# A change to a kernel

A Trainium2 kernel in Tile for eight cores. Each change is traced through the code before it is run; then its result is given, and at the end why.

## The inputs

From the reference program:

~~~python
kernel_name = 'mk_decoder_postln_d1_seqx_r8_faa8b7'
~~~

The reference program's inputs, by name, type and shape, before any split over the cores:

~~~text
x: bfloat16 [8, 256, 128]
ctx_1024: bfloat16 [8, 256, 128]
L0_attn_ln_w: bfloat16 [128]
L0_attn_ln_b: bfloat16 [128]
L0_attn_W_in: bfloat16 [128, 580]
L0_attn_dt_bias: bfloat16 [4]
L0_attn_A_log: bfloat16 [4]
L0_attn_D: bfloat16 [4]
L0_attn_rms_w: bfloat16 [256]
L0_attn_W_out: bfloat16 [256, 128]
L0_xattn_Wq: bfloat16 [128, 128]
L0_xattn_bq: bfloat16 [128]
L0_xattn_Wk: bfloat16 [128, 128]
L0_xattn_bk: bfloat16 [128]
L0_xattn_Wv: bfloat16 [128, 128]
L0_xattn_bv: bfloat16 [128]
L0_xattn_Wo: bfloat16 [128, 128]
L0_xattn_bo: bfloat16 [128]
L0_ffn_gate_kernel: bfloat16 [128, 8]
L0_ffn_w0: bfloat16 [8, 128, 512]
L0_ffn_w1: bfloat16 [8, 128, 512]
L0_ffn_wo: bfloat16 [8, 512, 128]
~~~

## The kernel

This version passes the check below.

~~~python
import numpy as np
import ml_dtypes
from concourse import bass, mybir
F32 = mybir.dt.float32
BF16 = mybir.dt.bfloat16
AF = mybir.ActivationFunctionType
ALU = mybir.AluOpType
PSUM = bass.MemoryType.PSUM
def input_shard_spec():
    return {
        "x": (("core_a", "core_b", "hbm"), None, None),
        "ctx_1024": (("core_a", "core_b", "hbm"), None, None),
    }
C_ID, C_SL, C_U, C_NG, C_HM, C_HB, C_TB, C_TC, C_END = 0, 128, 256, 384, 512, 516, 532, 788, 1044
def _consts():
    c = np.zeros((128, C_END), np.float32)
    i = np.arange(128)
    c[:, C_ID:C_ID + 128] = np.eye(128)
    c[:, C_SL:C_SL + 128] = i[:, None] > i[None, :]
    c[:, C_U:C_U + 128] = i[:, None] <= i[None, :]
    c[:, C_NG:C_NG + 128] = -30000.0 * (i[:, None] > i[None, :])
    t = np.arange(256, dtype=np.float32)
    inv = (1.0 / 10000.0 ** (np.arange(0, 16, 2, dtype=np.float32) / 16.0)).astype(np.float32)
    ang = t[None, :] * inv[:, None]
    cos = np.ones((32, 256), np.float32)
    sin = np.zeros((32, 256), np.float32)
    cos[0:16:2] = np.cos(ang)
    cos[1:16:2] = np.cos(ang)
    sin[0:16:2] = -np.sin(ang)
    sin[1:16:2] = np.sin(ang)
    c[:, C_TB:C_TB + 256] = 0.5 * np.concatenate([cos, sin, cos, sin], 0)
    c[:, C_TC:C_TC + 256] = 0.5 * np.concatenate([cos, cos, sin, sin], 0)
    for j in range(4):
        c[:, C_HM + j] = ((i // 8) % 4) == j
    c[:, C_HB:C_HB + 16] = (i[:, None] // 8) == np.arange(16)[None, :]
    return c.astype(ml_dtypes.bfloat16)
def kernel(tc, ins, outs):
    nc = tc.nc
    V, S, G, T, SP = nc.vector, nc.scalar, nc.gpsimd, nc.tensor, nc.sync
    out = outs[0]
    ctab = nc.inline_tensor(_consts(), name="ktab")
    with tc.sbuf_pool(name="sb", bufs=1) as sb:
        def st(shape, dt, name):
            return sb.tile(shape, dt, name=name)
        _ms = tc.manual_schedule()
        _ms.__enter__()
        x_sb = st([128, 2, 128], BF16, "x_sb")
        cst = st([128, C_END], BF16, "cst")
        WX = st([128, 580], BF16, "WX")
        lnw = st([128, 1], BF16, "lnw")
        lnb = st([128, 1], BF16, "lnb")
        brow = st([128, 260], BF16, "brow")
        e0 = st([128, 128], BF16, "e0")
        alog = st([128, 4], BF16, "alog")
        dsk = st([128, 4], BF16, "dsk")
        ctx = st([128, 2, 128], BF16, "ctx")
        wr = st([128, 4, 128], BF16, "wr")
        bq = st([128, 1], BF16, "bq")
        bk = st([128, 1], BF16, "bk")
        boc = st([128, 1], BF16, "boc")
        rmsw = st([128, 2], BF16, "rmsw")
        wout = st([128, 2, 128], BF16, "wout")
        gate = st([128, 8], BF16, "gate")
        w0 = st([128, 8, 512], BF16, "w0")
        w1 = st([128, 8, 512], BF16, "w1")
        wo = st([128, 8, 4, 128], BF16, "wo")
        def col(v):
            return v[:].rearrange("(p a) -> p a", a=1)
        def row(v):
            return v[:].rearrange("(a p) -> a p", a=1)
        V.memset(brow[:], 0.0)
        SP.dma_start(out=x_sb[:], in_=ins["x"][0].rearrange("(t p) d -> p t d", p=128))
        S.dma_start(out=WX[:], in_=ins["L0_attn_W_in"][:, :])
        SP.dma_start(out=cst[:, 0:C_TB], in_=ctab[:, 0:C_TB])
        S.dma_start(out=alog[:], in_=ins["L0_attn_A_log"][:].partition_broadcast(128))
        SP.dma_start(out=lnw[:], in_=col(ins["L0_attn_ln_w"]))
        S.dma_start(out=lnb[:], in_=col(ins["L0_attn_ln_b"]))
        SP.dma_start(out=brow[0:1, 0:4], in_=row(ins["L0_attn_dt_bias"]))
        SP.dma_start(out=cst[:, C_TB:], in_=ctab[:, C_TB:])
        SP.dma_start(out=dsk[:], in_=ins["L0_attn_D"][:].partition_broadcast(128))
        SP.dma_start(out=ctx[:], in_=ins["ctx_1024"][0].rearrange("(t p) d -> p t d", p=128))
        for i, nm in enumerate(("Wk", "Wv", "Wq", "Wo")):
            SP.dma_start(out=wr[:, i, :], in_=ins["L0_xattn_" + nm][:, :])
        SP.dma_start(out=wout[:], in_=ins["L0_attn_W_out"][:, :].rearrange("(c p) d -> p c d", p=128))
        SP.dma_start(out=rmsw[:], in_=ins["L0_attn_rms_w"][:].rearrange("(c p) -> p c", p=128))
        SP.dma_start(out=bk[:], in_=col(ins["L0_xattn_bk"]))
        SP.dma_start(out=brow[0:1, 4:132], in_=row(ins["L0_xattn_bv"]))
        SP.dma_start(out=bq[:], in_=col(ins["L0_xattn_bq"]))
        SP.dma_start(out=gate[:], in_=ins["L0_ffn_gate_kernel"][:, :])
        SP.dma_start(out=brow[0:1, 132:260], in_=row(ins["L0_xattn_bo"]))
        SP.dma_start(out=boc[:], in_=col(ins["L0_xattn_bo"]))
        for q in range(4):
            e2 = slice(2 * q, 2 * q + 2)
            SP.dma_start(out=w0[:, e2, :], in_=ins["L0_ffn_w0"][e2].rearrange("e d f -> d e f"))
            SP.dma_start(out=w1[:, e2, :], in_=ins["L0_ffn_w1"][e2].rearrange("e d f -> d e f"))
            SP.dma_start(out=wo[:, e2], in_=ins["L0_ffn_wo"][e2].rearrange("e (p c) d -> p e c d", p=128))
        ident = cst[:, C_ID:C_ID + 128]
        SLm = cst[:, C_SL:C_SL + 128]
        Um = cst[:, C_U:C_U + 128]
        NGm = cst[:, C_NG:C_NG + 128]
        ones = st([128, 128], BF16, "ones")
        V.memset(ones[:], 1.0)
        wz = st([128, 512], BF16, "wz")
        V.memset(wz[:], 0.0)
        nhalf = st([128, 2], F32, "nhalf")
        V.memset(nhalf[:], -0.5)
        ebase = st([128, 4], F32, "ebase")
        V.memset(ebase[:], float(np.float32(np.e)))
        V.memset(e0[:], 0.0)
        V.memset(e0[0:1, :], 1.0)
        mean1 = st([128, 128], BF16, "mean1")
        V.memset(mean1[:], 1.0 / 128)
        Vt = st([128, 2, 16, 9], BF16, "Vt")
        V.memset(Vt[:], 1.0)
        warm = st([128, 4], F32, "warm")
        S.activation(out=warm[:, 0:1], in_=nhalf[:, 0:1], func=AF.Softplus)
        def powh(dst, src):
            G.tensor_tensor(out=dst, in0=src, in1=nhalf[:, 0:dst.shape[1]], op=ALU.pow)
        bsts = {}
        def ln_a(src, eps, nm):
            bst = st([128, 6], F32, nm + "_st")
            mv = st([128, 2], F32, nm + "_mv")
            rs = st([128, 1], F32, nm + "_rs")
            V.bn_stats(out=bst[:], in_=src)
            V.bn_aggr(out=mv[:], in_=bst[:])
            V.tensor_scalar(out=rs[:], in0=mv[:, 1:2], scalar1=eps, scalar2=None, op0=ALU.add)
            powh(rs[:], rs[:])
            return mv, rs
        def norm(dst, src, mv, rs):
            V.tensor_scalar(out=dst, in0=src, scalar1=mv[:, 0:1], scalar2=rs[:], op0=ALU.subtract, op1=ALU.mult)
        OT = st([128, 2, 128], BF16, "OT")
        QT = st([128, 2, 128], BF16, "QT")
        Kx = st([128, 4, 256], BF16, "Kx")
        x1b = st([128, 2, 128], BF16, "x1b")
        y1 = st([128, 2, 128], F32, "y1")
        wT = st([128, 4, 128], BF16, "wT")
        Gc = st([128, 8], F32, "Gc")
        Gcb = st([128, 8], BF16, "Gcb")
        WG = st([128, 8], BF16, "WG")
        lgx = st([128, 2, 8], F32, "lgx")
        y1T = st([128, 2, 128], F32, "y1T")
        mv2, rs2 = [None, None], [None, None]
        isq8 = float(1.0 / np.sqrt(np.float32(8.0)))
        with tc.psum_pool(name="pP", bufs=1) as pP, tc.sbuf_pool(name="mw", bufs=4) as mw:
            pools = {}
            pAm = tc.psum_pool(name="pA", bufs=1)
            pools["a"] = pAm.__enter__()
            def ps(bank, shape, dt=F32, name="p"):
                return (pools["a"] if bank in "ABCD" else pP).tile(shape, dt, tag="bank" + bank, name=name)
            hTp = ps("A", [128, 256], BF16, "hTp")
            dtp = ps("B", [128, 2, 4], F32, "dtp")
            bcp = ps("C", [128, 2, 256], F32, "bcp")
            xp = ps("D", [128, 2, 256], F32, "xp")
            zp = ps("E", [128, 2, 256], F32, "zp")
            sg = [None, None, ps("F", [128, 4, 128], F32, "sg2")]
            def pe_warm(bank, n):
                w_ = ps(bank, [128, 512], F32, "wup")
                for _ in range(n):
                    T.matmul(w_[:], lhsT=ones[:], rhs=wz[:], start=True, stop=True)
            pe_warm("H", 8)
            bst = st([128, 2, 6], F32, "l1_st")
            mv1 = st([128, 2, 2], F32, "l1_mv")
            rs1 = st([128, 2], F32, "l1_rs")
            for t in range(2):
                V.bn_stats(out=bst[:, t, :], in_=x_sb[:, t, :])
            for t in range(2):
                V.bn_aggr(out=mv1[:, t, :], in_=bst[:, t, :])
            V.tensor_scalar(out=rs1[:], in0=mv1[:, :, 1], scalar1=1e-6, scalar2=None, op0=ALU.add)
            powh(rs1[:], rs1[:])
            aneg = st([128, 4], F32, "aneg")
            G.tensor_tensor(out=aneg[:], in0=ebase[:], in1=alog[:], op=ALU.pow)
            b_lhs = st([128, 2, 128], BF16, "b_lhs")
            for i in range(2):
                wsl = WX[:, 512 + 32 * i:544 + 32 * i]
                pr = wsl.rearrange("p (a b) -> p a b", b=2)
                if i == 0:
                    dst = b_lhs[:, 0, :].rearrange("p (r s k) -> p s r k", r=2, s=2)
                else:
                    dst = b_lhs[:, 1, :].rearrange("p (s r k) -> p s r k", r=2, s=2)
                V.tensor_copy(out=dst[:, 0], in_=wsl.unsqueeze(1).to_broadcast([128, 2, 32]))
                dsw = dst[:, 1].rearrange("p r (a b) -> p r a b", b=2)
                for b in range(2):
                    V.tensor_copy(out=dsw[:, :, :, b], in_=pr[:, :, 1 - b].unsqueeze(1).to_broadcast([128, 2, 16]))
            x2x = st([128, 2, 128], F32, "x2x")
            S.activation(out=x2x[:], in_=x_sb[:], func=AF.Copy, scale=2.0)
            xn = st([128, 2, 128], BF16, "xn")
            hT = st([128, 256], BF16, "hT")
            for t in range(2):
                V.tensor_scalar(out=xn[:, t, :], in0=x_sb[:, t, :], scalar1=mv1[:, t, 0:1], scalar2=rs1[:, t:t + 1],
                                op0=ALU.subtract, op1=ALU.mult)
                T.transpose(hTp[:, t * 128:(t + 1) * 128], xn[:, t, :], ident)
            V.tensor_scalar(out=hT[:], in0=hTp[:], scalar1=lnw[:], scalar2=lnb[:], op0=ALU.mult, op1=ALU.add)
            sg[0] = ps("A", [128, 4, 128], F32, "sg0")
            for t in range(2):
                T.matmul(dtp[:, t, :], lhsT=hT[:, t * 128:(t + 1) * 128], rhs=WX[:, 576:580], start=True, stop=False)
                T.matmul(dtp[:, t, :], lhsT=e0[:], rhs=brow[:, 0:4], start=False, stop=True)
            for i in range(2):
                T.matmul(bcp[:, i, :], lhsT=b_lhs[:, i, :], rhs=hT[:], start=True, stop=True)
            for t in range(2):
                T.matmul(xp[:, t, :], lhsT=hT[:, t * 128:(t + 1) * 128], rhs=WX[:, 256:512], start=True, stop=True)
            for c in range(2):
                T.matmul(zp[:, c, :], lhsT=WX[:, c * 128:(c + 1) * 128], rhs=hT[:], start=True, stop=True)
            dt = st([128, 2, 4], F32, "dt")
            S.activation(out=dt[:], in_=dtp[:], func=AF.Softplus)
            S.activation(out=warm[:, 1:2], in_=nhalf[:, 0:1], func=AF.Exp)
            sg[1] = ps("B", [128, 4, 128], F32, "sg1")
            ab = st([128, 2, 4], BF16, "ab")
            V.scalar_tensor_tensor(out=ab[:], in0=dt[:], scalar=-1.0, in1=aneg[:].unsqueeze(1).to_broadcast([128, 2, 4]),
                                   op0=ALU.mult, op1=ALU.mult)
            AU = st([128, 2, 4, 128], BF16, "AU")
            for t in range(2):
                V.tensor_tensor(out=AU[:, t], in0=Um.unsqueeze(1).to_broadcast([128, 4, 128]),
                                in1=ab[:, t, :].unsqueeze(2).to_broadcast([128, 4, 128]), op=ALU.mult)
            dth = st([128, 2, 4], F32, "dth")
            V.tensor_scalar(out=dth[:], in0=dt[:], scalar1=0.5, scalar2=None, op0=ALU.mult)
            idD = st([128, 4, 128], BF16, "idD")
            dskf = st([128, 4], F32, "dskf")
            G.tensor_scalar(out=dskf[:], in0=dsk[:], scalar1=0.5, scalar2=None, op0=ALU.mult)
            for h in range(4):
                G.tensor_scalar(out=idD[:, h, :], in0=ident, scalar1=dskf[:, h:h + 1], scalar2=None, op0=ALU.mult)
            woutw = st([128, 2, 128], BF16, "woutw")
            for c in range(2):
                G.tensor_scalar(out=woutw[:, c, :], in0=wout[:, c, :], scalar1=rmsw[:, c:c + 1], scalar2=16.0,
                                op0=ALU.mult, op1=ALU.mult)
            hmf = st([128, 4], F32, "hmf")
            bkm = st([128, 4], F32, "bkm")
            G.tensor_copy(out=hmf[:], in_=cst[:, C_HM:C_HM + 4])
            G.tensor_scalar(out=bkm[:], in0=hmf[:], scalar1=bk[:], scalar2=None, op0=ALU.mult)
            identf = st([128, 128], F32, "identf")
            G.tensor_copy(out=identf[:], in_=ident)
            for i in range(2):
                T.matmul(sg[i][:], lhsT=ident, rhs=NGm.unsqueeze(1).to_broadcast([128, 4, 128]), start=True, stop=False)
                T.matmul(sg[i][:], lhsT=SLm, rhs=AU[:, i], start=False, stop=True)
            tb = st([128, 2, 256], BF16, "tb")
            S.activation(out=tb[:], in_=bcp[:], func=AF.Tanh, scale=0.5)
            PBC = st([128, 2, 256], BF16, "PBC")
            V.scalar_tensor_tensor(out=PBC[:], in0=tb[:], scalar=1.0, in1=bcp[:], op0=ALU.add, op1=ALU.mult)
            V.tensor_tensor(out=PBC[:], in0=PBC[:], in1=cst[:, C_TB:C_TB + 512].rearrange("p (a b) -> p a b", a=2), op=ALU.mult)
            gp = ps("C", [128, 3, 128], F32, "gp")
            T.matmul(gp[:, 0, :], lhsT=PBC[:, 0, 0:128], rhs=PBC[:, 1, 0:128], start=True, stop=True)
            T.matmul(gp[:, 1, :], lhsT=PBC[:, 0, 128:256], rhs=PBC[:, 1, 128:256], start=True, stop=True)
            T.matmul(gp[:, 2, :], lhsT=PBC[:, 0, 0:128], rhs=PBC[:, 1, 128:256], start=True, stop=True)
            T.matmul(sg[2][:], lhsT=SLm, rhs=ab[:, 0, :].unsqueeze(2).to_broadcast([128, 4, 128]), start=True, stop=False)
            T.matmul(sg[2][:], lhsT=ones[:], rhs=AU[:, 1], start=False, stop=True)
            pe_warm("A", 2)
            tx = st([128, 2, 256], BF16, "tx")
            tz = st([128, 2, 256], BF16, "tz")
            sz = st([128, 2, 256], BF16, "sz")
            Px = st([128, 2, 256], BF16, "Px")
            Xc = st([128, 2, 256], BF16, "Xc")
            L = st([128, 3, 4, 128], BF16, "L")
            M = st([128, 3, 4, 128], BF16, "M")
            gs = st([128, 2, 128], BF16, "gs")
            S.activation(out=L[:, 0], in_=sg[0][:], func=AF.Exp)
            S.activation(out=tx[:], in_=xp[:], func=AF.Tanh, scale=0.5)
            S.activation(out=tz[:], in_=zp[:], func=AF.Tanh, scale=0.5)
            S.activation(out=L[:, 1], in_=sg[1][:], func=AF.Exp)
            def mkP(t):
                V.scalar_tensor_tensor(out=Px[:, t], in0=tx[:, t], scalar=1.0, in1=xp[:, t], op0=ALU.add, op1=ALU.mult)
                G.tensor_tensor(out=Xc[:, t].rearrange("p (h d) -> p h d", h=4), in0=Px[:, t].rearrange("p (h d) -> p h d", h=4),
                                in1=dth[:, t, :].unsqueeze(2).to_broadcast([128, 4, 64]), op=ALU.mult)
            def mkM(i):
                g_ = gp[:, 0, :] if i == 0 else gs[:, i - 1, :]
                V.tensor_tensor(out=M[:, i], in0=L[:, i], in1=g_.unsqueeze(1).to_broadcast([128, 4, 128]), op=ALU.mult)
            def mkz(t):
                s_ = slice(t * 128, t * 128 + 128)
                V.scalar_tensor_tensor(out=sz[:, :, s_], in0=tz[:, :, s_], scalar=1.0, in1=zp[:, :, s_], op0=ALU.add, op1=ALU.mult)
            mkP(0)
            mkM(0)
            S.copy(out=gs[:], in_=gp[:, 1:3, :])
            S.activation(out=L[:, 2], in_=sg[2][:], func=AF.Exp)
            mkz(0)
            mkP(1)
            wTp = ps("G", [128, 4, 128], BF16, "wTp")
            for i in range(4):
                T.transpose(wTp[:, i, :], wr[:, i, :], ident)
            S.copy(out=wT[:], in_=wTp[:])
            yz = st([128, 2, 2, 128], BF16, "yz")
            sq = st([128, 2, 2, 128], BF16, "sq")
            x1T = st([128, 2, 128], BF16, "x1T")
            yp, op_, ss_, rr = [None] * 2, [None] * 2, [None] * 2, [None] * 2
            def ystage(lt):
                yp[lt] = ps("AF"[lt], [128, 2, 128], F32, f"yp{lt}")
                for h in range(4):
                    dst = yp[lt][64 * (h % 2):64 * (h % 2) + 64, h // 2, :]
                    hs = slice(h * 64, h * 64 + 64)
                    T.matmul(dst, lhsT=Px[:, lt, hs], rhs=idD[:, h, :], start=True, stop=False)
                    if lt == 0:
                        T.matmul(dst, lhsT=Xc[:, 0, hs], rhs=M[:, 0, h, :], start=False, stop=True)
                    else:
                        T.matmul(dst, lhsT=Xc[:, 1, hs], rhs=M[:, 1, h, :], start=False, stop=False)
                        T.matmul(dst, lhsT=Xc[:, 0, hs], rhs=M[:, 2, h, :], start=False, stop=True)
            def yzstage(lt):
                V.tensor_tensor(out=yz[:, lt], in0=sz[:, :, lt * 128:(lt + 1) * 128], in1=yp[lt][:], op=ALU.mult)
                V.tensor_tensor(out=sq[:, lt], in0=yz[:, lt], in1=yz[:, lt], op=ALU.mult)
                ss_[lt] = ps("CA"[lt], [128, 1], F32, f"ss{lt}")
                op_[lt] = ps("BG"[lt], [128, 128], F32, f"op{lt}")
                for c in range(2):
                    T.matmul(ss_[lt][:], lhsT=sq[:, lt, c, :], rhs=ones[:, 0:1], start=(c == 0), stop=(c == 1))
                for c in range(2):
                    T.matmul(op_[lt][:, 0:128], lhsT=yz[:, lt, c, :], rhs=woutw[:, c, :], start=(c == 0), stop=(c == 1))
            def rms(lt):
                rr[lt] = st([128, 1], F32, f"rr{lt}")
                V.tensor_scalar(out=rr[lt][:], in0=ss_[lt][:], scalar1=4e-6 * 256, scalar2=None, op0=ALU.add)
                powh(rr[lt][:], rr[lt][:])
            def y1stage(lt):
                V.scalar_tensor_tensor(out=y1[:, lt, :], in0=op_[lt][:, 0:128], scalar=rr[lt][:], in1=x2x[:, lt, :],
                                       op0=ALU.mult, op1=ALU.add)
            def ln2(lt):
                mv2[lt], rs2[lt] = ln_a(y1[:, lt, :], 1e-5, f"l2{lt}")
            def x1norm(lt):
                norm(x1b[:, lt, :], y1[:, lt, :], mv2[lt], rs2[lt])
            def x1stage(lt):
                x1Tp = ps("AF"[lt], [128, 128], BF16, f"x1Tp{lt}")
                T.transpose(x1Tp[:], x1b[:, lt, :], ident)
                V.tensor_copy(out=x1T[:, lt], in_=x1Tp[:])
            def qstage(lt):
                qp = ps("BG"[lt], [128, 128], F32, f"qp{lt}")
                T.matmul(qp[:], lhsT=wT[:, 2, :], rhs=x1T[:, lt], start=True, stop=True)
                V.tensor_scalar(out=QT[:, lt], in0=qp[:], scalar1=bq[:], scalar2=None, op0=ALU.add)
            ystage(0)
            cTp = ps("H", [128, 256], BF16, "cTp")
            cT = st([128, 256], BF16, "cT")
            for t in range(2):
                T.transpose(cTp[:, t * 128:(t + 1) * 128], ctx[:, t, :], ident)
            S.copy(out=cT[:], in_=cTp[:])
            yzstage(0)
            mkM(1)
            rms(0)
            mkM(2)
            ystage(1)
            mkz(1)
            kp = ps("C", [128, 256], F32, "kp")
            T.matmul(kp[:], lhsT=wT[:, 0, :], rhs=cT[:], start=True, stop=True)
            vp = ps("D", [128, 2, 128], F32, "vp")
            for t in range(2):
                T.matmul(vp[:, t, :], lhsT=cT[:, t * 128:(t + 1) * 128], rhs=wT[:, 1, :], start=True, stop=False)
                T.matmul(vp[:, t, :], lhsT=e0[:], rhs=brow[:, 4:132], start=False, stop=True)
            for j in range(4):
                S.activation(out=Kx[:, j, :], in_=kp[:], func=AF.Identity, scale=hmf[:, j:j + 1], bias=bkm[:, j:j + 1])
            S.copy(out=Vt[:, :, :, 0:8], in_=vp[:].rearrange("p t (h d) -> p t h d", d=8))
            def router_xa(t):
                y1Tp = ps("H", [128, 128], F32, f"y1Tp{t}")
                T.transpose(y1Tp[:], y1[:, t, :], identf[:])
                V.tensor_copy(out=y1T[:, t, :], in_=y1Tp[:])
            def router_xb(t):
                lgp = ps("H", [128, 8], F32, f"lgp{t}")
                T.matmul(lgp[:], lhsT=y1T[:, t, :], rhs=Gc[:], start=True, stop=True)
                V.tensor_scalar(out=lgx[:, t, :], in0=lgp[:], scalar1=rs2[t][:], scalar2=None, op0=ALU.mult)
            y1stage(0)
            ln2(0)
            gm = ps("H", [128, 32], F32, "gm")
            T.matmul(gm[:, 0:8], lhsT=mean1[:], rhs=gate[:], start=True, stop=True)
            pe_warm("E", 2)
            yzstage(1)
            pe_warm("E", 2)
            x1norm(0)
            rms(1)
            x1stage(0)
            pe_warm("E", 1)
            y1stage(1)
            qstage(0)
            pe_warm("E", 1)
            V.tensor_tensor(out=Gc[:], in0=gate[:], in1=gm[:, 0:8], op=ALU.subtract)
            V.tensor_copy(out=Gcb[:], in_=Gc[:])
            ln2(1)
            pAm.__exit__(None, None, None)
            res = st([128, 2, 128], BF16, "res")
            gcount = [0]
            def pg(shape, dt=F32, name="g"):
                gcount[0] += 1
                return ps("GH"[gcount[0] % 2], shape, dt, name)
            xT = st([128, 2, 128], BF16, "xT")
            xe = st([128, 2, 8, 128], BF16, "xe")
            sps, pts, os_ = {}, {}, {}
            def s_unit(u):
                pS = pools["s"]
                t, jj, gg = u // 4, (u // 2) % 2, u % 2
                sps[u] = pS.tile([128, 2, 512], F32, tag="s", bufs=2, name="sp")
                sv = sps[u][:].rearrange("p g (j k q) -> p g j k q", j=2, k=2)
                for ji in range(2):
                    for kt in range(2):
                        for gi in range(2):
                            g, j = 2 * gg + gi, 2 * jj + ji
                            T.matmul(sv[:, gi, ji, kt, :], lhsT=Kx[32 * g:32 * g + 32, j, kt * 128:(kt + 1) * 128],
                                     rhs=QT[32 * g:32 * g + 32, t, :], start=True, stop=True)
            def e_unit(u):
                pts[u] = mw.tile([128, 2, 2, 2, 128], BF16, tag="pt", name="pt")
                S.activation(out=pts[u][:].rearrange("p g j k q -> p g (j k q)"), in_=sps[u][:], func=AF.Exp, scale=isq8)
            def o_unit(u):
                t, jj, gg = u // 4, (u // 2) % 2, u % 2
                if u == 0:
                    oboth = ps("E", [128, 2, 16, 9], F32, "os")
                    os_[0], os_[1] = oboth[:, 0], oboth[:, 1]
                for gi in range(2):
                    for ji in range(2):
                        h = 4 * (2 * gg + gi) + 2 * jj + ji
                        for kt in range(2):
                            T.matmul(os_[t][:, h, :], lhsT=pts[u][:, gi, ji, kt, :], rhs=Vt[:, kt, h, :],
                                     start=(kt == 0), stop=(kt == 1))
            R = {}
            def r0(t):
                rec = st([128, 16], F32, f"rec{t}")
                on = st([128, 16, 8], BF16, f"on{t}")
                V.reciprocal(out=rec[:], in_=os_[t][:, :, 8])
                V.tensor_tensor(out=on[:], in0=os_[t][:, :, 0:8], in1=rec[:].unsqueeze(2).to_broadcast([128, 16, 8]), op=ALU.mult)
                R[t, "on"] = on
            def r0b(t):
                on = R[t, "on"]
                oTp = pg([128, 128], BF16, "oTp")
                T.transpose(oTp[:], on[:].rearrange("p h d -> p (h d)"), ident)
                V.tensor_copy(out=OT[:, t, :], in_=oTp[:])
            def r1(t):
                ap_ = R[t, "ap"] = pg([128, 136], F32, "ap")
                T.matmul(ap_[:, 0:128], lhsT=ident, rhs=x1b[:, t, :], start=True, stop=False)
                T.matmul(ap_[:, 0:128], lhsT=e0[:], rhs=brow[:, 132:260], start=False, stop=False)
                T.matmul(ap_[:, 0:128], lhsT=OT[:, t, :], rhs=wT[:, 3, :], start=False, stop=True)
                T.matmul(ap_[:, 128:136], lhsT=boc[:].to_broadcast([128, 128]), rhs=Gcb[:], start=True, stop=False)
                T.matmul(ap_[:, 128:136], lhsT=OT[:, t, :], rhs=WG[:], start=False, stop=True)
            def r2(t):
                ap_ = R[t, "ap"]
                R[t, "ln"] = ln_a(ap_[:, 0:128], 1e-5, f"l3{t}")
                lgs = R[t, "lgs"] = st([128, 8], F32, f"lgs{t}")
                V.tensor_tensor(out=lgs[:], in0=lgx[:, t, :], in1=ap_[:, 128:136], op=ALU.add)
                m8 = st([128, 8], F32, f"m8{t}")
                V.max(out=m8[:], in_=lgs[:])
                nb = R[t, "nb"] = st([128, 1], F32, f"nb{t}")
                V.tensor_scalar(out=nb[:], in0=m8[:, 0:1], scalar1=m8[:, 1:2], scalar2=0.5, op0=ALU.add, op1=ALU.mult)
                mk = R[t, "mk"] = st([128, 8], F32, f"mk{t}")
                V.tensor_scalar(out=mk[:], in0=lgs[:], scalar1=m8[:, 1:2], scalar2=0.5, op0=ALU.is_ge, op1=ALU.mult)
            def r3(t):
                mv3, rs3 = R[t, "ln"]
                d8 = R[t, "d8"] = st([128, 8], F32, f"d8{t}")
                V.tensor_scalar(out=d8[:], in0=R[t, "lgs"][:], scalar1=R[t, "nb"][:], scalar2=rs3[:], op0=ALU.subtract, op1=ALU.mult)
                x2b = R[t, "x2b"] = st([128, 128], BF16, f"x2b{t}")
                norm(x2b[:], R[t, "ap"][:, 0:128], mv3, rs3)
                xTp = pg([128, 128], BF16, "xTp")
                T.transpose(xTp[:], x2b[:], ident)
                V.tensor_copy(out=xT[:, t, :], in_=xTp[:])
            def r3t(t):
                tg = R[t, "tg"] = st([128, 8], F32, f"tg{t}")
                S.activation(out=tg[:], in_=R[t, "d8"][:], func=AF.Tanh)
            def r4(t):
                cb = R[t, "cb"] = st([128, 8], BF16, f"cb{t}")
                V.scalar_tensor_tensor(out=cb[:], in0=R[t, "tg"][:], scalar=1.0, in1=R[t, "mk"][:], op0=ALU.add, op1=ALU.mult)
            def r5(t, hf):
                cbp = pg([128, 4, 128], F32, "cbp")
                for e in range(4):
                    T.matmul(cbp[:, e, :], lhsT=R[t, "cb"][:, 4 * hf + e:4 * hf + e + 1].to_broadcast([128, 128]), rhs=ident,
                             start=True, stop=True)
                R[t, "cbp", hf] = cbp
            def r6(t, hf):
                V.tensor_tensor(out=xe[:, t, 4 * hf:4 * hf + 4, :], in0=xT[:, t, :].unsqueeze(1).to_broadcast([128, 4, 128]),
                                in1=R[t, "cbp", hf][:], op=ALU.mult)
            def acc_start(t):
                R[t, "acc"] = ps("FE"[t], [128, 128], F32, f"moe{t}")
                T.matmul(R[t, "acc"][:], lhsT=ident, rhs=R[t, "x2b"][:], start=True, stop=False)
            H = {}
            done = [0, 0]
            OFF = (4, 6, 9, 11, 13)
            def m_h1(u):
                t, e = u // 8, u % 8
                H[u, 1] = pools["h"].tile([128, 512], F32, tag="h", bufs=4, name="h1")
                for c in range(4):
                    T.matmul(H[u, 1][:, c * 128:(c + 1) * 128], lhsT=w0[:, e, c::4], rhs=xT[:, t, :], start=True, stop=True)
            def m_h2(u):
                t, e = u // 8, u % 8
                H[u, 2] = pools["h"].tile([128, 512], F32, tag="h", bufs=4, name="h2")
                for c in range(4):
                    T.matmul(H[u, 2][:, c * 128:(c + 1) * 128], lhsT=w1[:, e, c::4], rhs=xe[:, t, e, :], start=True, stop=True)
            def m_silu(u):
                sl = H[u, "sl"] = mw.tile([128, 512], BF16, tag="sl", name="sl")
                S.activation(out=sl[:], in_=H[u, 1][:], func=AF.Silu)
            def m_mul(u):
                it = H[u, "it"] = mw.tile([128, 512], BF16, tag="it", name="it")
                if u in OFF:
                    h2s = mw.tile([128, 512], BF16, tag="h2s", bufs=2, name="h2s")
                    S.copy(out=h2s[:], in_=H[u, 2][:])
                    G.tensor_tensor(out=it[:], in0=H[u, "sl"][:], in1=h2s[:], op=ALU.mult)
                else:
                    V.tensor_tensor(out=it[:], in0=H[u, "sl"][:], in1=H[u, 2][:], op=ALU.mult)
            def m_wo(u):
                t, e = u // 8, u % 8
                for c in range(4):
                    T.matmul(R[t, "acc"][:], lhsT=H[u, "it"][:, c * 128:(c + 1) * 128], rhs=wo[:, e, c, :],
                             start=False, stop=(done[t] == 7 and c == 3))
                done[t] += 1
            def fin_a(t):
                R[t, "ln4"] = ln_a(R[t, "acc"][:], 1e-5, f"l4{t}")
            def fin_b(t):
                norm(res[:, t, :], R[t, "acc"][:], *R[t, "ln4"])
            pSm = tc.psum_pool(name="pS", bufs=1, reuse_waits="tile")
            pools["s"] = pSm.__enter__()
            s_unit(0)
            s_unit(1)
            e_unit(0)
            T.matmul(gm[:, 8:16], lhsT=wr[:, 3, :], rhs=Gcb[:], start=True, stop=True)
            V.tensor_copy(out=WG[:], in_=gm[:, 8:16])
            router_xa(0)
            x1norm(1)
            x1stage(1)
            router_xb(0)
            qstage(1)
            for u in range(8):
                if u:
                    e_unit(u)
                if u == 4:
                    r0b(0)
                if u == 5:
                    r1(0)
                    r2(0)
                if u + 2 < 8:
                    s_unit(u + 2)
                o_unit(u)
                if u == 0:
                    router_xa(1)
                if u == 1:
                    router_xb(1)
                if u == 3:
                    r0(0)
                if u == 6:
                    r3(0)
                pe_warm("F", 1)
            r3t(0)
            pSm.__exit__(None, None, None)
            pHm = tc.psum_pool(name="pH", bufs=1, reuse_waits="tile")
            pools["h"] = pHm.__enter__()
            S.activation(out=warm[:, 2:3], in_=nhalf[:, 0:1], func=AF.Silu)
            r0(1)
            r4(0)
            m_h1(0)
            m_h1(1)
            r5(0, 0)
            r5(0, 1)
            r6(0, 0)
            r0b(1)
            m_h2(0)
            acc_start(0)
            r6(0, 1)
            r1(1)
            side = {0: lambda: r2(1), 1: lambda: (r3(1), r3t(1)), 2: lambda: (r4(1), r5(1, 0), r5(1, 1)),
                    3: lambda: r6(1, 0), 4: lambda: r6(1, 1), 5: lambda: acc_start(1)}
            pend = []
            for u in range(16):
                if u + 1 < 16:
                    m_h2(u + 1)
                if u + 2 < 16:
                    m_h1(u + 2)
                m_silu(u)
                m_mul(u)
                pend.append((u + (3 if u in OFF else 1), u))
                for due, v in sorted(pend):
                    if due <= u:
                        m_wo(v)
                        pend.remove((due, v))
                        if v // 8 == 0 and done[0] == 8:
                            fin_a(0)
                            side[u + 1] = lambda: fin_b(0)
                if u in side:
                    side[u]()
            for due, v in sorted(pend):
                m_wo(v)
            fin_a(1)
            fin_b(1)
            pHm.__exit__(None, None, None)
        every = [st([128, 8, 128], BF16, f"every{t}") for t in range(2)]
        _ms.__exit__(None, None, None)
        with tc.collective(replica_groups=[list(range(8))], shared_outs=[every[0][:], every[1][:]], sems=2) as cc:
            incs = []
            for t in range(2):
                incs.append(cc.remote_dma_broadcast_einops(every[t][:], res[:, t, :], remote_sem=cc.sems[t],
                                                           repeat="R p d -> S p R d"))
            for t in range(2):
                cc.wait_inc(cc.sems[t], incs[t], acquire=[every[t][:]])
        for t in range(2):
            nc.sync.dma_start(out=out[:, t * 128:(t + 1) * 128, :].rearrange("r p d -> p r d"), in_=every[t][:])
~~~

## The check

Each version is built for the chip and then run in the instruction-level simulator with its race detector on. The run must end, and the outputs must be finite and agree with the reference within bounds. A version can fail by a data race, a semaphore race, a deadlock, NaN or inf, wrong values, a read of memory that it has not written, or a refusal by the build. The simulator fills memory that was never written with NaN and refuses most reads of bytes that still belong to an earlier tile. Tile gives a tile its slot at its first write; tiles of one tag take their slots in the order in which the code first writes them, while other ready work may be reordered; a deadlock over slots is found when the kernel is built. The race detector takes semaphore waits and drains, with what follows from them, as order. Queue order serves between TensorE's matmuls and transposes, except in the row-tile case below; on another engine it does not order a compute instruction's write after an earlier compute instruction's read, whatever the distance. It also counts as data races, when nothing orders them, two engines on one PSUM bank and 32-partition quadrant, reads included; two matmuls from different row tiles of one tiling mode into one bank and quadrant; and two Pool instructions in which different Q7 cores both read or both write the same 16 partitions, the cores being counted from each operand's start partition. A wait on an engine's compute instruction covers its earlier compute instructions. Most reads of SBUF or PSUM bytes last written under another tensor's name are refused, padding included.

## Change 1, to the kernel above

~~~diff
--- before.py
+++ after.py
@@ -110,8 +110,12 @@
         V.memset(e0[0:1, :], 1.0)
         mean1 = st([128, 128], BF16, "mean1")
         V.memset(mean1[:], 1.0 / 128)
-        Vt = st([128, 2, 16, 9], BF16, "Vt")
-        V.memset(Vt[:], 1.0)
+        Vx = st([128, 2, 4, 4, 32], BF16, "Vx")
+        Ox = st([128, 4, 32], BF16, "Ox")
+        G.memset(Vx[:], 0.0)
+        G.memset(Ox[:], 0.0)
+        for j in range(4):
+            G.memset(Ox[:, j, 8 * j:8 * j + 8], 1.0)
         warm = st([128, 4], F32, "warm")
         S.activation(out=warm[:, 0:1], in_=nhalf[:, 0:1], func=AF.Softplus)
         def powh(dst, src):
@@ -311,7 +315,7 @@
             def x1norm(lt):
                 norm(x1b[:, lt, :], y1[:, lt, :], mv2[lt], rs2[lt])
             def x1stage(lt):
-                x1Tp = ps("AF"[lt], [128, 128], BF16, f"x1Tp{lt}")
+                x1Tp = ps("AG"[lt], [128, 128], BF16, f"x1Tp{lt}")
                 T.transpose(x1Tp[:], x1b[:, lt, :], ident)
                 V.tensor_copy(out=x1T[:, lt], in_=x1Tp[:])
             def qstage(lt):
@@ -338,7 +342,10 @@
                 T.matmul(vp[:, t, :], lhsT=e0[:], rhs=brow[:, 4:132], start=False, stop=True)
             for j in range(4):
                 S.activation(out=Kx[:, j, :], in_=kp[:], func=AF.Identity, scale=hmf[:, j:j + 1], bias=bkm[:, j:j + 1])
-            S.copy(out=Vt[:, :, :, 0:8], in_=vp[:].rearrange("p t (h d) -> p t h d", d=8))
+            for j in range(4):
+                for t in range(2):
+                    S.copy(out=Vx[:, t, :, j, 8 * j:8 * j + 8],
+                           in_=vp[:, t, :].rearrange("p (g j d) -> p g j d", g=4, j=4)[:, :, j, :])
             def router_xa(t):
                 y1Tp = ps("H", [128, 128], F32, f"y1Tp{t}")
                 T.transpose(y1Tp[:], y1[:, t, :], identf[:])
@@ -353,7 +360,7 @@
             T.matmul(gm[:, 0:8], lhsT=mean1[:], rhs=gate[:], start=True, stop=True)
             pe_warm("E", 2)
             yzstage(1)
-            pe_warm("E", 2)
+            pe_warm("E", 3)
             x1norm(0)
             rms(1)
             x1stage(0)
@@ -374,42 +381,38 @@
             xe = st([128, 2, 8, 128], BF16, "xe")
             sps, pts, os_ = {}, {}, {}
             def s_unit(u):
-                pS = pools["s"]
                 t, jj, gg = u // 4, (u // 2) % 2, u % 2
-                sps[u] = pS.tile([128, 2, 512], F32, tag="s", bufs=2, name="sp")
-                sv = sps[u][:].rearrange("p g (j k q) -> p g j k q", j=2, k=2)
+                sps[u] = pools["s"].tile([128, 2, 2, 2, 128], F32, tag="s", bufs=2, name="sp")
                 for ji in range(2):
                     for kt in range(2):
                         for gi in range(2):
                             g, j = 2 * gg + gi, 2 * jj + ji
-                            T.matmul(sv[:, gi, ji, kt, :], lhsT=Kx[32 * g:32 * g + 32, j, kt * 128:(kt + 1) * 128],
+                            T.matmul(sps[u][:, gi, ji, kt, :], lhsT=Kx[32 * g:32 * g + 32, j, kt * 128:(kt + 1) * 128],
                                      rhs=QT[32 * g:32 * g + 32, t, :], start=True, stop=True)
             def e_unit(u):
                 pts[u] = mw.tile([128, 2, 2, 2, 128], BF16, tag="pt", name="pt")
-                S.activation(out=pts[u][:].rearrange("p g j k q -> p g (j k q)"), in_=sps[u][:], func=AF.Exp, scale=isq8)
-            def o_unit(u):
-                t, jj, gg = u // 4, (u // 2) % 2, u % 2
+                S.activation(out=pts[u][:], in_=sps[u][:], func=AF.Exp, scale=isq8)
+            nd = {}
+            def o_pair(u):
+                t, jj = u // 4, (u // 2) % 2
                 if u == 0:
-                    oboth = ps("E", [128, 2, 16, 9], F32, "os")
-                    os_[0], os_[1] = oboth[:, 0], oboth[:, 1]
-                for gi in range(2):
-                    for ji in range(2):
-                        h = 4 * (2 * gg + gi) + 2 * jj + ji
-                        for kt in range(2):
-                            T.matmul(os_[t][:, h, :], lhsT=pts[u][:, gi, ji, kt, :], rhs=Vt[:, kt, h, :],
-                                     start=(kt == 0), stop=(kt == 1))
+                    nd["n"] = ps("E", [128, 2, 128], F32, "num")
+                    nd["d"] = ps("F", [128, 2, 128], F32, "den")
+                for ji in range(2):
+                    for kt in range(2):
+                        j = 2 * jj + ji
+                        fl = dict(start=(j == 0 and kt == 0), stop=(j == 3 and kt == 1))
+                        for g in range(4):
+                            T.matmul(nd["n"][32 * g:32 * g + 32, t, :], lhsT=Vx[:, kt, g, j, :], rhs=pts[u + g // 2][:, g % 2, ji, kt, :],
+                                     tile_position=(0, 32 * g), **fl)
+                        for g in range(4):
+                            T.matmul(nd["d"][32 * g:32 * g + 32, t, :], lhsT=Ox[:, j, :], rhs=pts[u + g // 2][:, g % 2, ji, kt, :],
+                                     tile_position=(0, 32 * g), **fl)
             R = {}
             def r0(t):
-                rec = st([128, 16], F32, f"rec{t}")
-                on = st([128, 16, 8], BF16, f"on{t}")
-                V.reciprocal(out=rec[:], in_=os_[t][:, :, 8])
-                V.tensor_tensor(out=on[:], in0=os_[t][:, :, 0:8], in1=rec[:].unsqueeze(2).to_broadcast([128, 16, 8]), op=ALU.mult)
-                R[t, "on"] = on
-            def r0b(t):
-                on = R[t, "on"]
-                oTp = pg([128, 128], BF16, "oTp")
-                T.transpose(oTp[:], on[:].rearrange("p h d -> p (h d)"), ident)
-                V.tensor_copy(out=OT[:, t, :], in_=oTp[:])
+                rec = st([128, 128], F32, f"rec{t}")
+                V.reciprocal(out=rec[:], in_=nd["d"][:, t, :])
+                V.tensor_tensor(out=OT[:, t, :], in0=rec[:], in1=nd["n"][:, t, :], op=ALU.mult)
             def r1(t):
                 ap_ = R[t, "ap"] = pg([128, 136], F32, "ap")
                 T.matmul(ap_[:, 0:128], lhsT=ident, rhs=x1b[:, t, :], start=True, stop=False)
@@ -453,7 +456,7 @@
                 V.tensor_tensor(out=xe[:, t, 4 * hf:4 * hf + 4, :], in0=xT[:, t, :].unsqueeze(1).to_broadcast([128, 4, 128]),
                                 in1=R[t, "cbp", hf][:], op=ALU.mult)
             def acc_start(t):
-                R[t, "acc"] = ps("FE"[t], [128, 128], F32, f"moe{t}")
+                R[t, "acc"] = ps("EF"[t], [128, 128], F32, f"moe{t}")
                 T.matmul(R[t, "acc"][:], lhsT=ident, rhs=R[t, "x2b"][:], start=True, stop=False)
             H = {}
             done = [0, 0]
@@ -493,34 +496,31 @@
             pools["s"] = pSm.__enter__()
             s_unit(0)
             s_unit(1)
-            e_unit(0)
             T.matmul(gm[:, 8:16], lhsT=wr[:, 3, :], rhs=Gcb[:], start=True, stop=True)
             V.tensor_copy(out=WG[:], in_=gm[:, 8:16])
             router_xa(0)
-            x1norm(1)
-            x1stage(1)
-            router_xb(0)
-            qstage(1)
             for u in range(8):
-                if u:
-                    e_unit(u)
-                if u == 4:
-                    r0b(0)
+                e_unit(u)
+                if u + 2 < 8:
+                    s_unit(u + 2)
                 if u == 5:
                     r1(0)
                     r2(0)
-                if u + 2 < 8:
-                    s_unit(u + 2)
-                o_unit(u)
+                if u % 2:
+                    o_pair(u - 1)
                 if u == 0:
+                    x1norm(1)
+                    x1stage(1)
+                if u == 1:
+                    router_xb(0)
+                    qstage(1)
                     router_xa(1)
-                if u == 1:
+                if u == 2:
                     router_xb(1)
                 if u == 3:
                     r0(0)
                 if u == 6:
                     r3(0)
-                pe_warm("F", 1)
             r3t(0)
             pSm.__exit__(None, None, None)
             pHm = tc.psum_pool(name="pH", bufs=1, reuse_waits="tile")
@@ -533,11 +533,10 @@
             r5(0, 0)
             r5(0, 1)
             r6(0, 0)
-            r0b(1)
             m_h2(0)
+            r1(1)
+            r6(0, 1)
             acc_start(0)
-            r6(0, 1)
-            r1(1)
             side = {0: lambda: r2(1), 1: lambda: (r3(1), r3t(1)), 2: lambda: (r4(1), r5(1, 0), r5(1, 1)),
                     3: lambda: r6(1, 0), 4: lambda: r6(1, 1), 5: lambda: acc_start(1)}
             pend = []
~~~

### Trace

**Step 1. Hunks in order.**
1. `Vt` (576 B per partition) is replaced by `Vx` [128,2,4,4,32] BF16 (1024 B) and `Ox` [128,4,32] BF16 (256 B). Both are filled by `G.memset`.
2. `x1Tp1` moves from bank F to bank G.
3. One `S.copy` from `vp` becomes eight, into `Vx`.
4. A second `pe_warm("E", 2)` becomes 3.
5. The sp tile becomes 5-D, and `e_unit` uses it without rearrange. `o_unit` becomes `o_pair`, with `num` in bank E, `den` in bank F and `tile_position`. `r0` writes `OT` directly, and `r0b` is gone.
6. `acc_start` swaps to "EF".
7. The attention loop is reordered, and `pe_warm("F", 1)` is removed.
8. In the tail, `r0b(1)` goes; `r1(1)` now precedes `r6(0, 1)` and `acc_start(0)`.

**Step 2. Fill of Vx and Ox.** Who writes every byte that a matmul reads? `G.memset(Vx[:], 0.0)` covers all 512 elements of a partition. `S.copy(out=Vx[:, t, :, j, 8 * j:8 * j + 8]` then writes [128,4,8]. Its input, `"p (g j d) -> p g j d"` cut at `j`, is also [128,4,8].
For j=0, t=0 the source columns are 32g..32g+7; for j=3, t=1 they are 32g+24..32g+31. So head h = 4g+j lands in block (g, j) at columns 8j..8j+7.
Pool to ScalarE is a write after a write on the tile `Vx`, which the tracker orders with a semaphore. The `Ox` memsets rewrite parts of `Ox`, all from partition 0, so each Q7 core meets only its own partitions. ScalarE reads PSUM and writes SBUF, both legal. Sound.

**Step 3. Score tile.** Does 5-D indexing put different row tiles into one bank? `sps[u][:, gi, ji, kt, :]` has 2·2·128 fp32 = 2 KiB per `gi`, so `gi` selects the bank, as the old `g` axis did.
Unit 0 (gg=0) writes row tiles 0 and 32 into two separate banks. Unit 1 (gg=1) uses rows 64 and 96 in the other slot. Unit 2 returns to the first slot with gg=0 again, after `e_unit(0)` has read it. Each bank keeps one row tile; no collision.
The `e_unit` access pattern has free dims 2,2,2,128 on both sides. The Trainium skill describes an operand as a start address with a 4-D list of step/count pairs. The free dims are contiguous on both sides.

**Step 4. o_pair indices.** For u=0, t=0 and jj=0: g=0,1 read `pts[0]` with gi 0,1; g=2,3 read `pts[1]`. That matches g = 2gg+gi. For u=2, jj=1, so j=2,3 from `pts[2]` and `pts[3]`. For u=6, t=1, j=2,3, from `pts[6]` and `pts[7]`.
The calls fall at loop trips 1, 3, 5 and 7, just after `e_unit` of that trip, so both pts tiles exist. The `pt` tag has 4 slots; `pts[4]` takes slot 0 at trip 4, after `o_pair(0)` at trip 1. No cycle.

**Step 5. Accumulation.** Can one `start` wipe another open group? For t=0, `start` holds only at j=0, kt=0, and `stop` at j=3, kt=1. In each quadrant g of bank E there is one group of 8 matmuls, and the same in bank F.
The t=1 group opens in `o_pair(4)`, after t=0 closed in `o_pair(2)`. The Trainium skill's PSUM page says that `first_mm` clears bits, not data, over the bank and the quadrants written, so the t=0 sums survive and the four g groups are independent.
Every matmul has K=128 at row 0, so there are no differing row tiles. The column position 32g equals the output's start partition, and M=32. The operands are BF16 SBUF with N=128. Legal.

**Step 6. Values.** Output partition 32g+8j+d receives Σ over keys of V[h,d]·P; the other j blocks add exact zeros. `Ox[:, j, :]` has ones at 8j..8j+7, so `den` holds the head's sum on the same partition. All 32 columns of each quadrant are covered by j=0..3, so no reciprocal of zero arises.
`OT[:, t, :]` is indexed (h d) by query, as the removed transpose gave. `r0` takes `rec` from SBUF and only `num` from PSUM, so there is one PSUM tensor input. Agrees.

**Step 7. Bank order E and F.** E: `zp`, several `wup`, `num`, `moe0`. `zp`'s last reader is `mkz(1)`, before the `wup` tiles. F: `sg2`, `yp1`, `den`, `moe1`. `yp1` is read in `yzstage(1)`.
`r0(1)` is the last reader of `num` and `den`, and stands before `acc_start(0)` in the code.
VectorE reads t=0 in `r0(0)` at trip 3 while `o_pair(4)` at trip 5 writes t=1 in the same banks. These are the same tensors, so the bank tracker orders the pair.

**Step 8. Bank order G and H.** G: `wTp`, `op1` (read by `y1stage(1)`), `x1Tp1` at trip 0, `qp1` at trip 1. H, after the first `wup`: `cTp`, `gm`, `y1Tp0`, `lgp0`, `y1Tp1`, `lgp1`. Each is read before the next is first written.
`pg` count: `ap`(0) 1→H, `xTp` 2→G, `cbp` 3→H and 4→G, `ap`(1) 5→H, `xTp` 6→G, `cbp` 7→H and 8→G. `ap`(1) needs `cbp` 3 freed, and `r6(0, 0)` precedes it. `xTp` 6 needs `cbp` 4 freed; `r6(0, 1)` precedes the `side` calls. `ap`(0) is last read by the `norm` in `r3(0)`, before `cbp` 3. No slot is awaited by its own successor.

**Step 9. Loop order.** Is `QT[:, 1]` ready for `s_unit(4)`? That unit is written at trip 2; `qstage(1)` runs at trip 1, after `x1stage(1)` at trip 0. `s_unit(2)` and `s_unit(3)` use t=0.
`r1(0)` at trip 5 reads `OT[:, 0]` from `r0(0)` at trip 3, and `WG` from before the loop. `router_xb(0)` and `router_xb(1)` write `lgx` by trip 2, and `r2(0)` reads its t=0 part at trip 5.
TensorE at trip 0 waits on `e_unit(0)` and on `x1norm(1)`. Neither waits on a later TensorE instruction.

**Step 10. pA closing.** Does any moved line use pool A after its exit? `x1stage(1)` now takes G, `qstage(1)` takes G, and the router lines take H. None names A to D.

**Step 11. Weighing.** No fault survives. The riskiest access is `r0(0)` reading `nd["d"]` and `nd["n"]` beside the t=1 matmuls in those banks; it closes on both halves being slices of one tile, `nd["n"] = ps("E", [128, 2, 128], F32, "num")` and its `den` twin. What remains is whether the builder takes `tile_position` without further arguments, which the printed lines do not show. The forecast is a pass.

Verdict before the run: it passes the check (chance of passing: 87 in 100).

### Result

The version passed the check.

## Why change 1 passed

A near version deadlocked:

~~~text
concourse.bass_interp.DeadlockException: Deadlock detected!
Tile x1Tp1_492 (needed by I-493, InstMatmult from kernel.py::319) is waiting for a slot of tag 'bankF' of pool 'pP' (bufs=1); all of that tag's slots are held by den_474.
If the tiles on a line above must be live at the same time, raise bufs= for their tag or give some of them another tag.
Core 0, ins I-494, InstTensorCopy from kernel.py::320 deadlocked waiting for instruction I-493, InstMatmult from kernel.py::319 to complete in instruction I-494
Core 0, ins I-498, InstMatmult from kernel.py::388 deadlocked waiting for instruction I-493, InstMatmult from kernel.py::319 to start in instruction I-498
[cut]
~~~

From that version to this one:

~~~diff
--- before.py
+++ after.py
@@ -316,5 +316,5 @@
                 norm(x1b[:, lt, :], y1[:, lt, :], mv2[lt], rs2[lt])
             def x1stage(lt):
-                x1Tp = ps("AF"[lt], [128, 128], BF16, f"x1Tp{lt}")
+                x1Tp = ps("AG"[lt], [128, 128], BF16, f"x1Tp{lt}")
                 T.transpose(x1Tp[:], x1b[:, lt, :], ident)
                 V.tensor_copy(out=x1T[:, lt], in_=x1Tp[:])
@@ -382,27 +382,31 @@
             sps, pts, os_ = {}, {}, {}
             def s_unit(u):
-                t, j = u // 4, u % 4
-                sps[u] = pools["s"].tile([128, 4, 2, 128], F32, tag="s", bufs=2, name="sp")
-                for kt in range(2):
-                    for g in (0, 2, 1, 3):
-                        T.matmul(sps[u][:, g, kt, :], lhsT=Kx[32 * g:32 * g + 32, j, kt * 128:(kt + 1) * 128],
-                                 rhs=QT[32 * g:32 * g + 32, t, :], start=True, stop=True)
+                t, jj, gg = u // 4, (u // 2) % 2, u % 2
+                sps[u] = pools["s"].tile([128, 2, 2, 2, 128], F32, tag="s", bufs=2, name="sp")
+                for ji in range(2):
+                    for kt in range(2):
+                        for gi in range(2):
+                            g, j = 2 * gg + gi, 2 * jj + ji
+                            T.matmul(sps[u][:, gi, ji, kt, :], lhsT=Kx[32 * g:32 * g + 32, j, kt * 128:(kt + 1) * 128],
+                                     rhs=QT[32 * g:32 * g + 32, t, :], start=True, stop=True)
             def e_unit(u):
-                pts[u] = mw.tile([128, 4, 2, 128], BF16, tag="pt", name="pt")
+                pts[u] = mw.tile([128, 2, 2, 2, 128], BF16, tag="pt", name="pt")
                 S.activation(out=pts[u][:], in_=sps[u][:], func=AF.Exp, scale=isq8)
             nd = {}
-            def o_unit(u):
-                t, j = u // 4, u % 4
+            def o_pair(u):
+                t, jj = u // 4, (u // 2) % 2
                 if u == 0:
                     nd["n"] = ps("E", [128, 2, 128], F32, "num")
                     nd["d"] = ps("F", [128, 2, 128], F32, "den")
-                for kt in range(2):
-                    fl = dict(start=(j == 0 and kt == 0), stop=(j == 3 and kt == 1))
-                    for g in range(4):
-                        T.matmul(nd["n"][32 * g:32 * g + 32, t, :], lhsT=Vx[:, kt, g, j, :], rhs=pts[u][:, g, kt, :],
-                                 tile_position=(0, 32 * g), **fl)
-                    for g in range(4):
-                        T.matmul(nd["d"][32 * g:32 * g + 32, t, :], lhsT=Ox[:, j, :], rhs=pts[u][:, g, kt, :],
-                                 tile_position=(0, 32 * g), **fl)
+                for ji in range(2):
+                    for kt in range(2):
+                        j = 2 * jj + ji
+                        fl = dict(start=(j == 0 and kt == 0), stop=(j == 3 and kt == 1))
+                        for g in range(4):
+                            T.matmul(nd["n"][32 * g:32 * g + 32, t, :], lhsT=Vx[:, kt, g, j, :], rhs=pts[u + g // 2][:, g % 2, ji, kt, :],
+                                     tile_position=(0, 32 * g), **fl)
+                        for g in range(4):
+                            T.matmul(nd["d"][32 * g:32 * g + 32, t, :], lhsT=Ox[:, j, :], rhs=pts[u + g // 2][:, g % 2, ji, kt, :],
+                                     tile_position=(0, 32 * g), **fl)
             R = {}
             def r0(t):
@@ -503,5 +507,6 @@
                     r1(0)
                     r2(0)
-                o_unit(u)
+                if u % 2:
+                    o_pair(u - 1)
                 if u == 0:
                     x1norm(1)
~~~

The easiest place to break was bank F, which is tag `bankF` with one slot. `den` takes that slot at its first write, in `o_pair(0)` at trip 1, and holds it until `r0(1)` has read it after the loop. A tile of the same tag first written inside that span would wait for a release that cannot come if that last read depends on it.

Two differences from the near version remove the wait, and by the order of first writes either would be enough. One is the line `x1Tp = ps("AG"[lt], [128, 128], BF16, f"x1Tp{lt}")`, which puts `x1Tp1` in bank G, last used by `op1`, whose reader `y1stage(1)` is already past.

The near version had `"AF"[lt]` and called `o_unit(u)` at trip 0, before `x1stage(1)`. The message says so: `x1Tp1_492` waits for `bankF`, "all of that tag's slots are held by den_474". The transpose I-493 cannot start, its copy I-494 waits, and so does the matmul I-498. `den`'s t=1 half needs `s_unit(4)`, which needs `QT[:, 1]`, hence `x1T[:, 1]` from that very transpose.

In this version `o_pair` is also delayed to odd trips, so `den` is first written after `x1stage(1)` in trip 0. That second safeguard, taken alone, was not run. The earlier kernel was protected because its F tiles in the loop were only `wup` warm-ups.

On a chip. No chip run of this version is shown, and a pass in the simulator leaves that open.

The trace in hindsight. The forecast was right. The deciding place is Step 8's G list, "`x1Tp1` at trip 0", with Step 10; Step 7's F list "`sg2`, `yp1`, `den`, `moe1`" rightly has no `x1Tp1`. The trace never said what `x1Tp1` in F would have done, so it reached the cause only as a slot order that closes.

Recounted: `Vx` has 2·4·4·32 = 1024 elements per partition, 2048 B; `Ox` 256 B; 8 matmuls per quadrant and bank for each `t`; `pg` calls 1 to 8 alternate H, G. Step 1's "1024 B" and Step 2's "all 512 elements of a partition" are therefore false by a factor of two. The slip does no harm, because `G.memset(Vx[:], 0.0)` fills the whole tile whatever its size.

Step 11 left open whether the builder takes `tile_position`; the pass settles that it does here. It also settles for the checker the doubts over the four contiguous free dimensions of `e_unit` and the shared `num`/`den` banks. Step 7's "the bank tracker orders the pair" rests on Tile's stated behaviour.

To carry over. When a tile in a one-slot tag is made to live across a loop, list every other tile of that tag first written between its own first write and its last read, and check that none of them feeds the work which that last read needs or, under `tc.manual_schedule`, stands ahead of that work on its engine.
